# A change to a kernel

A Trainium2 kernel in raw Bass. Each change is traced through the code before it is run; then its result is given, and at the end why.

## The inputs

From the reference program:

~~~python
kernel_name = 'mk_prb_d1_jaxref_r2_6b548a'
_drawn_inputs = setup_inputs
def setup_inputs(seed: int=0):
    np.random.seed(seed)
    _w = jnp.asarray
    def _L0_attn_setup():
        import jax, jax.numpy as jnp
        import numpy as np
        N, B, C = (144, 64, 512)
        H = 16
        P_PER_TASK = 4
        NUM_TASKS = 7
        def _prompt_mask(n, p, num_tasks, dtype):
            P = (num_tasks + 1) * p
            r = jnp.arange(n)[:, None]
            c = jnp.arange(n)[None, :]
            blocked = (c < P) & ~((r < P) & (r >= c // p * p))
            return jnp.where(blocked, -jnp.inf, 0.0).astype(dtype)
        key = jax.random.key(seed)
        k1, k2, k3 = jax.random.split(key, 3)
        x = jax.random.normal(k1, (N, B, C), dtype=jnp.float32)
        Wqkv = jax.random.normal(k2, (3 * C, C), dtype=jnp.float32) * 0.02
        bqkv = jnp.zeros((3 * C,), dtype=jnp.float32)
        Wproj = jax.random.normal(k3, (C, C), dtype=jnp.float32) * 0.02
        bproj = jnp.zeros((C,), dtype=jnp.float32)
        return {'x': x, 'Wqkv': Wqkv, 'bqkv': bqkv, 'Wproj': Wproj, 'bproj': bproj}
    _L0_attn_in = _L0_attn_setup()
    def _L0_ffn_setup():
        import jax, jax.numpy as jnp
        import numpy as np
        FP8_MAX = 448.0
        SCALE = 1.0
        _FP8_DTYPE = getattr(jnp, 'float8_e4m3fn', jnp.float16)
        def quantize_e4m3(t, scale):
            return jnp.clip(t / scale, -FP8_MAX, FP8_MAX).astype(_FP8_DTYPE)
        key = jax.random.key(seed)
        kx, kw = jax.random.split(key)
        B, N, C, F = (8, 2048, 512, 512)
        x = jax.random.normal(kx, (B, N, C), dtype=jnp.float32)
        weight = jax.random.normal(kw, (F, C), dtype=jnp.float32) * 0.02
        bias = jnp.zeros((F,), dtype=jnp.float32)
        return {'x': x, 'weight': weight, 'bias': bias}
    _L0_ffn_in = _L0_ffn_setup()
    _d = {'L0_attn_x': _L0_attn_in['x'], 'L0_attn_Wqkv': _L0_attn_in['Wqkv'], 'L0_attn_bqkv': _L0_attn_in['bqkv'], 'L0_attn_Wproj': _L0_attn_in['Wproj'], 'L0_attn_bproj': _L0_attn_in['bproj'], 'L0_ffn_weight': _L0_ffn_in['weight'], 'L0_ffn_bias': _L0_ffn_in['bias']}
    _x0 = _d['L0_attn_x']
    _d['L0_attn_x'] = jax.random.normal(jax.random.fold_in(jax.random.key(seed), 1), (8, 2048, 512), dtype=_x0.dtype)
    del _x0
    return _d
def setup_inputs(seed=0):
    import zlib
    import numpy as np
    out = dict(_drawn_inputs(seed))
    spreads = {'L0_attn_bqkv': (0.0, 0.1), 'L0_attn_bproj': (0.0, 0.1), 'L0_ffn_bias': (0.0, 0.1)}
    factors = {}
    for name, (base, spread) in spreads.items():
        noise = np.random.default_rng([zlib.crc32(name.encode()), seed]).standard_normal(out[name].shape)
        drawn = base * np.exp(spread * noise) if base else spread * noise
        out[name] = jnp.asarray(drawn.astype(out[name].dtype))
    for name, factor in factors.items():
        out[name] = (out[name] * factor).astype(out[name].dtype)
    return out
~~~

## The kernel

This version passes the check below. Parts that the changes do not touch are left out, as marked.

~~~python
from contextlib import ExitStack
import concourse.bass as bass
from concourse import mybir
F32 = mybir.dt.float32
F16 = mybir.dt.float16
BF16 = mybir.dt.bfloat16
FP8 = mybir.dt.float8e4
I32 = mybir.dt.int32
ALU = mybir.AluOpType
ACT = mybir.ActivationFunctionType
AX_X = mybir.AxisListType.X
AX_XY = mybir.AxisListType.XY
P = 128
N = 8
B = 2048
C = 512
H = 16
D = C // H
KC = C // P
QKV = 3 * C
EPS = 1e-5
PROMPT = 4
TILES = N * B // P
PAIR = 2 * N
QUAD = 4 * C
# ... lines 26 to 28 left out
L_STATS, L_CENTRE, L_NORM, L_KV, L_Q, L_FIRST, L_QK, L_SHIFT, L_SOFT, L_PV, L_SUM, L_RES, L_SPLIT, L_LIN, L_PROJ = \
    1, 2, 3, 4, 5, 7, 8, 9, 10, 11, 12, 12, 13, 14, 15
XT, OT, PRODS = 4, 2, 4
def units_before(n):
    g, r = n // N, n % N
    return UNITS * g + r + max(0, r - 4)
def keys_of(n):
    return PROMPT if n % N < PROMPT else N
def key_units(n):
    return [(units_before(n) + q, 4 * q) for q in range(1 if n % N < PROMPT else 2)]
def heavy_count(i, n):
    return i * N + (n // N) * 4 + max(0, n % N - 3)
def last_unit(n):
    return units_before(n + 1) - 1
def tile_count(i, n):
    return i * PAIR + (n + 1)
def ring_count(i, n, size):
    return i * (PAIR // size) + n // size + 1
def unit_count(i, u):
    return i * (2 * UNITS) + (u + 1)
# ... lines 49 to 54 stand in the diff
    return isinstance(i, int) and (i, j) == (0, first_slot)
def run_slots(eng, slot):
    for j in range(PAIR):
        slot(0, j)
# ... lines 59 to 65 stand in the diff
    out_v = out.rearrange("n (i two b) c -> n i two b c", two=2, b=P)
    with ExitStack() as ctx:
# ... lines 68 to 71 left out
        def sem(name):
            return ctx.enter_context(nc.semaphore(name))
        wqkv_hi = sb("wqkv_hi", [P, KC, QKV], F16)
        wqkv_lo = sb("wqkv_lo", [P, KC, QKV], F16)
        wproj_hi = sb("wproj_hi", [P, KC, C], F16)
        wproj_lo = sb("wproj_lo", [P, KC, C], F16)
        wffn_q = sb("wffn_q", [P, KC, C], BF16)
        out_bias_rows = sb("out_bias_rows", [P, C], BF16)
        q_bias = sb("q_bias", [P, C], F32)
        k_bias = sb("k_bias", [P, C], F32)
        v_bias_col = sb("v_bias_col", [P, KC], F32)
        bqkv_nat = sb("bqkv_nat", [P, QKV // P], F32)
        ones = sb("ones", [P, P], BF16)
        ident = sb("ident", [P, P], F32)
        amax_part = sb("amax_part", [P, 4], F32)
# ... lines 87 to 92 left out
        exp_scale = sb("exp_scale", [P, 1], F32)
        out_scale = sb("out_scale", [P, 1], F32)
        out_unscale = sb("out_unscale", [P, 1], F32)
        minus_half = sb("minus_half", [P, 1], F32)
        xn = sb("xn", [P, 4, C], F32)
        xs = sb("xs", [P, 4, C], F32)
# ... lines 99 to 103 left out
        x16 = sb("x16", [P, 2, 2 * C], F16)
        x8 = sb("x8", [P, 2, C], FP8)
        xT = sb("xT", [P, XT, 2 * KC, P], F16)
        xT8 = sb("xT8", [P, PAIR, KC // 2, P], F16)
        kv = sb("kv", [P, 2 * 2 * N * C], F32)
        k_all = kv[:, 0:2 * N * C].rearrange("p (g m c) -> p g m c", g=2, m=N)
        v_all = kv[:, 2 * N * C:4 * N * C].rearrange("p (g c m) -> p g c m", g=2, m=N)
        linear16 = sb("linear16", [P, C], F16)
        prod_qk = sb("prod_qk", [P, 5, C], F32)
        q_first = sb("q_first", [P, C], F32)
        scores = sb("scores", [P, 2, H, N], F32)
        row_max = sb("row_max", [P, 2, H], F32)
        shifted = sb("shifted", [P, 2, H, N], F32)
        exps = sb("exps", [P, 4, H, N], F32)
        row_sum = sb("row_sum", [P, H], F32)
        inv_sum = sb("inv_sum", [P, 4, H], F32)
        probs = sb("probs", [P, 2, H, N], F32)
        prod_pv = sb("prod_pv", [P, PRODS, QUAD], F32)
        o_nat = sb("o_nat", [P, 2, C], F32)
        o16 = sb("o16", [P, 2, 2 * C], F16)
        oT = sb("oT", [P, OT, 2 * KC, P], F16)
        projected = sb("projected", [P, C], F32)
        k_ps, v_ps, lin_ps, proj_ps = (bank(n) for n in ("k_ps", "v_ps", "lin_ps", "proj_ps"))
        q_ps = tuple(bank(f"q_ps{k}") for k in range(4))
        wqk_nat = kv[:, 4096:8192].rearrange("p (j c) -> p j c", c=C)
        wv_nat = kv[:, 12288:14336].rearrange("p (j c) -> p j c", c=C)
        wproj_nat = kv[:, 14336:16384].rearrange("p (j c) -> p j c", c=C)
        wffn_nat, clipped = (prod_pv[:, k, :] for k in range(2))
# ... lines 132 to 134 left out
        bo_all, bffn_all = (prod_pv[:, 2, k * C:(k + 1) * C] for k in range(2))
# ... lines 136 to 142 left out
        wproj_loaded = sem("wproj_loaded")
        wffn_loaded = sem("wffn_loaded")
# ... lines 145 to 147 left out
        v_bias_loaded = sem("v_bias_loaded")
        out_biases_loaded = sem("out_biases_loaded")
# ... lines 150 to 179 left out
        x_loaded = [sem(f"x_loaded{k}") for k in range(4)]
        res_loaded = [sem(f"res_loaded{k}") for k in range(4)]
        y_stored = [sem(f"y_stored{k}") for k in range(4)]
        xT_moved = [sem(f"xT_moved{k}") for k in range(XT)]
        xT8_moved = [sem(f"xT8_moved{k}") for k in range(2)]
        oT_moved = [sem(f"oT_moved{k}") for k in range(OT)]
# ... lines 186 to 193 left out
        x_lo_ready = sem("x_lo_ready")
        k_preset, q_preset, proj_preset = (sem(n) for n in ("k_preset", "q_preset", "proj_preset"))
        q_summed, k_summed, v_summed, lin_summed = (
            sem(n) for n in ("q_summed", "k_summed", "v_summed", "lin_summed"))
        k_kept, v_kept, lin_rounded = (sem(n) for n in ("k_kept", "v_kept", "lin_rounded"))
        qk_multiplied = sem("qk_multiplied")
        q_copied = sem("q_copied")
        first_key_multiplied = sem("first_key_multiplied")
        qk_reduced = sem("qk_reduced")
        max_ready = sem("max_ready")
        shifted_ready = sem("shifted_ready")
        exps_ready = sem("exps_ready")
        sum_ready = sem("sum_ready")
        inv_ready = sem("inv_ready")
        probs_ready = sem("probs_ready")
        pv_multiplied = sem("pv_multiplied")
        pv_summed = sem("pv_summed")
        o_hi_ready = sem("o_hi_ready")
        o_lo_ready = sem("o_lo_ready")
# ... lines 213 to 218 stand in the diff
        PART_BANKS = (lin_ps, proj_ps, v_ps, q_ps[0], q_ps[1], q_ps[2], lin_ps, proj_ps,
                      q_ps[0], q_ps[1], q_ps[2], lin_ps, lin_ps, proj_ps, lin_ps, proj_ps)
# ... lines 221 to 231 left out
        def part_place(w):
            what, c = w // KC, w % KC
# ... lines 234 to 238 left out
        def _(sp):
            Wqkv_v = Wqkv.rearrange("(j p) c -> p j c", p=P)
            def load_x(i, n):
# ... lines 242 to 262 stand in the diff
                    after(sp, x_lo_ready, tile_count(i, n - 4))
                    load_x(i, n)
# ... lines 265 to 278 left out
                if live(i, j, L_NORM):
# ... lines 280 to 283 left out
                    sp.sem_inc(xT8_free_seen, 1)
                    sp.dma_start_transpose(xT8[:, n % PAIR, :, :],
                                           x8[:, n % 2, :].bitcast(F16)).then_inc(xT8_moved[n % 2], 16)
                    after(sp, x_lo_ready, tile_count(i, n))
                    sp.sem_inc(x_lo_seen, 1)
# ... lines 289 to 294 stand in the diff
                        sp.dma_start_transpose(wffn_q[:, :, o * P:(o + 1) * P],
                                               wffn_16[:, o * C:(o + 1) * C]).then_inc(wffn_transposed, 16)
                if live(i, j, L_PROJ):
                    n = j - L_PROJ
# ... lines 299 to 305 stand in the diff
        def _(pool):
            nc.gpsimd.memset(ident[:, :], 0.0).then_inc(consts_set, 1)
# ... lines 308 to 329 left out
            def scale_bias(b, loaded, what, ready):
                pool.wait_ge(scales_ready, SCALE_OF[what] + 1)
                pool.wait_ge(loaded, 16)
                nc.gpsimd.tensor_scalar(b[:, :], b[:, :], scale_at(what), 1.0, ALU.mult, ALU.mult).then_inc(ready, 1)
            def scale_out_biases():
                pool.wait_ge(scales_ready, 3)
                pool.wait_ge(out_biases_loaded, 32)
                nc.gpsimd.tensor_tensor(bo_all, bo_all, bffn_all, ALU.add).then_inc(bias_steps, 1)
# ... lines 338 to 343 stand in the diff
                o = prod_pv[:, u % PRODS, :].rearrange("p (h d m) -> p h d m", d=D, m=4)
                after(pool, probs_ready, tile_count(i, n))
                after(pool, v_kept, tile_count(i, N * (n // N) + m0 + 3))
                after(pool, pv_summed, unit_count(i, u - PRODS))
                nc.gpsimd.tensor_tensor(o, v, p, ALU.mult).then_inc(pv_multiplied, 1)
            def slot(i, j):
# ... lines 350 to 355 left out
                if at(i, j, 9):
                    pool.wait_ge(out_bias_summed, 1)
                    split_into_rows(bo_all, out_bias_rows)
                if at(i, j, L_PV):
# ... lines 360 to 385 stand in the diff
                    after(pool, xn_ready, tile_count(i, n - 2))
                    nc.gpsimd.tensor_tensor(rstd[:, n % 2, :], var_eps[:, :], minus_half[:, :],
                                            ALU.pow).then_inc(rstd_ready, 1)
                if live(i, j, L_NORM):
                    n = j - L_NORM
                    after(pool, x_hi_q_ready, tile_count(i, n))
                    nc.gpsimd.tensor_tensor(x16[:, n % 2, C:2 * C], xn[:, n % 4, :], x16[:, n % 2, 0:C],
                                            ALU.subtract).then_inc(x_lo_ready, 1)
                if live(i, j, L_PV):
                    n = j - L_PV
# ... lines 396 to 414 stand in the diff
                for w in range(first, last):
                    hi, _, c, col, what = part_place(w)
                    act.wait_ge(scales_ready, SCALE_OF[what] + 1)
                    act.wait_ge(w_transposed, w + 1)
                    nc.scalar.activation(hi[:, c, col:col + 512], PART_BANKS[w][:, :], ACT.Copy,
                                         scale=scale_at(what)).then_inc(w_hi_ready, 1)
# ... lines 421 to 428 left out
            def slot(i, j):
# ... lines 430 to 516 left out
                if live(i, j, L_KV):
                    n = j - L_KV
                    g = n // N
# ... lines 520 to 526 stand in the diff
                for w in range(first, last):
                    what, c = w // KC, w % KC
                    if w % KC == 0:
                        pe.wait_ge(w_loaded[what], 16)
# ... lines 531 to 540 left out
            def turn_tops(s):
                parts = (0, 1) if s == 0 else (s + 1,)
                pe.wait_ge(amax_parts, parts[-1] + 1)
                for a, part in enumerate(parts):
                    last_one = nc.tensor.transpose(TOP_BANKS[s][0:1, a * P:(a + 1) * P], amax_part[:, part:part + 1],
                                                   ident[:, :])
                last_one.then_inc(amax_turned, 1)
            def spread_scale(s):
                pe.wait_ge(scale_row_ready, s + 1)
                nc.tensor.matmul(TOP_BANKS[s][:, 2 * P:2 * P + 2], ones[0:1, :], scale_row16[:, :], start=True,
                                 stop=True).then_inc(scale_spread, 1)
# ... lines 552 to 570 left out
            def slot(i, j):
# ... lines 572 to 596 left out
                if live(i, j, L_LIN):
                    n = j - L_LIN
                    x8_pairs = xT8[:, n % PAIR, :, :].bitcast(FP8).rearrange("p j (t e) -> p j t e", e=2)
                    for c in range(KC):
                        last = nc.tensor.matmul(lin_ps[:, :], x8_pairs[:, c // 2, :, c % 2], wffn_q[:, c, :],
                                                start=c == 0, stop=c == KC - 1)
                    last.then_inc(lin_summed, 1)
                if live(i, j, L_KV):
                    n = j - L_KV
                    t = xT[:, n % XT, :, :]
                    after(pe, xT_moved[n % XT], 16 * ring_count(i, n, XT))
# ... lines 608 to 623 stand in the diff
                    split_products(q_ps[n % 4], xT[:, n % XT, :, :], wqkv_hi, wqkv_lo, 0,
                                   first=False).then_inc(q_summed, 1)
# ... lines 626 to 632 stand in the diff
                part = amax_part[:, what:what + 1]
                dve.wait_ge(w_loaded[what], 16)
                step = nc.vector.tensor_reduce(part, whole(what), AX_X, ALU.max, apply_absolute_value=True)
                if what in (VALUES, PROJ):
# ... lines 637 to 642 stand in the diff
                                            apply_absolute_value=True).then_inc(amax_steps, 1)
                dve.wait_ge(amax_steps, 2 if what == KEYS else 3)
                nc.vector.scalar_tensor_tensor(out=part, in0=bias_amax[:, :], scalar=1.0 / 256, in1=part,
                                               op0=ALU.mult, op1=ALU.max).then_inc(amax_parts, 1)
# ... lines 647 to 685 left out
            def scores_of_unit(i, n, u, m0):
                after(dve, q_summed, tile_count(i, n))
                after(dve, k_kept, tile_count(i, N * (n // N) + m0 + 3))
                after(dve, qk_reduced, unit_count(i, u - 1))
                shared = keys_of(n) == N and m0 == 0
                row, m1 = (0, m0 + 1) if shared else (1, m0)
                k = k_all[:, (n // N) % 2, m1:m0 + 4, :]
                qb = q_ps[n % 4][:, :].unsqueeze(1).broadcast_to([P, m0 + 4 - m1, C])
                nc.vector.tensor_tensor(prod_qk[:, 1:1 + m0 + 4 - m1, :], qb, k, ALU.mult).then_inc(qk_multiplied, 1)
                after(dve, qk_multiplied, unit_count(i, u))
                if shared:
                    after(dve, first_key_multiplied, heavy_count(i, n))
                after(dve, shifted_ready, tile_count(i, n - 2))
# ... lines 699 to 710 stand in the diff
                if at(i, j, 4):
                    low_parts(KC, 2 * KC)
                    largest_of_rows(QUERIES)
                    scale_of(1)
                if at(i, j, 5):
# ... lines 716 to 723 stand in the diff
                                            ALU.max).then_inc(wffn_clipped, 1)
                    nc.vector.tensor_scalar(half_w, wffn_nat, 0.5, FP8_MAX / 2, ALU.mult, ALU.min).then_inc(wffn_halved, 1)
# ... lines 726 to 763 left out
                if live(i, j, L_SUM):
                    n = j - L_SUM
                    units = len(key_units(n))
                    place = units_before(n) % PRODS
# ... lines 768 to 774 left out
                    nc.vector.bn_aggr(mean_var[:, n % 2, :], stats[:, :]).then_inc(mean_var_ready, 1)
                if live(i, j, L_QK):
# ... lines 777 to 799 stand in the diff
    import concourse.bacc as bacc
# ... lines 801 to 812 left out
~~~

## The check

Each version is built for the chip and then run in the instruction-level simulator with its race detector on. The run must end, and the outputs must be finite and agree with the reference within bounds. A version can fail by a data race, a semaphore race, a deadlock, NaN or inf, wrong values, a read of memory that it has not written, or a refusal by the build. The simulator fills memory that was never written with NaN and refuses most reads of bytes that still belong to an earlier tile.

## Change 1, to the kernel above

~~~diff
--- before.py
+++ after.py
@@ -49,6 +49,18 @@
 def after(eng, sem, count):
     if not isinstance(count, int) or count > 0:
         eng.wait_ge(sem, count)
+ENDING = TILES + 5
+SUMMED = (TILES - 7, TILES - 6, TILES - 5, TILES - 3, TILES - 2, TILES - 1)
+SHARED = TILES - 3
+IN_TURN = (TILES - 9, TILES - 8, TILES - 7, TILES - 6, TILES - 5, TILES - 3, TILES - 2, TILES - 4, TILES - 1)
+FIRST_LATE = TILES - 8
+LATE_XS = TILES - 4
+def turn(t):
+    return IN_TURN[0] + 1 + IN_TURN.index(t)
+def late_turn(t):
+    return IN_TURN.index(t)
+def summed_turn(t):
+    return SUMMED.index(t) + 1
 def live(i, j, lag):
     return not isinstance(i, int) or 0 <= i * PAIR + j - lag < TILES
 def at(i, j, first_slot):
@@ -59,7 +71,7 @@
     for i in range(1, TILES // PAIR):
         for j in range(PAIR):
             slot(i, j)
-    for j in range(PAIR):
+    for j in range(ENDING - TILES):
         slot(TILES // PAIR, j)
 def attention_and_fp8_linear(nc, x, Wqkv, bqkv, Wproj, bproj, Wffn, bffn, out):
     x_v = x.rearrange("n (i two b) c -> n i two b c", two=2, b=P)
@@ -213,6 +225,27 @@
         proj_summed = sem("proj_summed")
         proj_scaled = sem("proj_scaled")
         y_ready = sem("y_ready")
+        o_turned_sum, late_hi_ready, o_rest_ready, late_lo_ready, minus_ident_ready = (
+            sem(n) for n in ("o_turned_sum", "late_hi_ready", "o_rest_ready", "late_lo_ready", "minus_ident_ready"))
+        late_shifted, late_p_ready, late_pv_multiplied, late_o_lo_ready, late_y_ready = (
+            sem(n) for n in ("late_shifted", "late_p_ready", "late_pv_multiplied", "late_o_lo_ready", "late_y_ready"))
+        def late_bank(t):
+            return {0: proj_ps, 1: q_ps[0], 2: q_ps[1], 3: q_ps[2]}[(late_turn(t) - 1) % 4] if t >= FIRST_LATE else proj_ps
+        def sum_bank(t):
+            return (k_ps, v_ps)[(summed_turn(t) - 1) % 2]
+        def late_oT(t):
+            return xT[:, t % XT, :, :] if t in SUMMED else oT[:, t % OT, :, :]
+        def late_xs(t):
+            return xn[:, t % 4, :] if t >= LATE_XS else xs[:, t % 4, :]
+        def late_products_place(t, q):
+            if t >= TILES - 2:
+                at = (0, 2 * N * C)[TILES - 1 - t] + q * QUAD
+                return kv[:, at:at + QUAD]
+            return prod_pv[:, (units_before(t) + q) % PRODS, :]
+        def second_p(t):
+            at = 4 * H * (t - SHARED)
+            return q_ps[3][:, at:at + 4 * H].rearrange("p (h m) -> p h m", m=4)
+        minus_ident = x16[:, 0, 0:P]
         banks = (lin_ps, proj_ps, k_ps, v_ps, *q_ps)
         KEYS, VALUES, QUERIES, PROJ = range(4)
         w_loaded = (wk_loaded, wv_loaded, wq_loaded, wproj_loaded)
@@ -242,21 +275,14 @@
                 sp.dma_start(xn[:, n % 4, :], x_v[n % N, i, n // N]).then_inc(x_loaded[n % 4], 16)
             sp.dma_start(wqk_nat[:, 0:KC], Wqkv_v[:, KC:2 * KC]).then_inc(wk_loaded, 16)
             load_x(0, 0)
+            load_x(0, 1)
             sp.dma_start(wv_nat, Wqkv_v[:, 2 * KC:3 * KC]).then_inc(wv_loaded, 16)
             sp.dma_start(bqkv_nat[:, :], bqkv.rearrange("(p j) -> p j", p=P)).then_inc(bqkv_loaded, 16)
-            load_x(0, 1)
             sp.dma_start(k_bias[:, :], bqkv[C:2 * C].partition_broadcast(P)).then_inc(bk_loaded, 16)
             sp.dma_start(wqk_nat[:, KC:2 * KC], Wqkv_v[:, 0:KC]).then_inc(wq_loaded, 16)
             load_x(0, 2)
             sp.dma_start(q_bias[:, :], bqkv[0:C].partition_broadcast(P)).then_inc(bq_loaded, 16)
             load_x(0, 3)
-            sp.dma_start(wproj_nat, Wproj.rearrange("(j p) c -> p j c", p=P)).then_inc(wproj_loaded, 16)
-            with nc.allow_non_contiguous_dma(reason="512 numbers, once"):
-                sp.dma_start(v_bias_col[:, :], bqkv[2 * C:3 * C].rearrange("(k p) -> p k", p=P)).then_inc(v_bias_loaded, 16)
-            sp.dma_start(bo_all, bproj.partition_broadcast(P)).then_inc(out_biases_loaded, 16)
-            sp.dma_start(bffn_all, bffn.partition_broadcast(P)).then_inc(out_biases_loaded, 16)
-            sp.dma_start(wffn_nat.rearrange("p (j c) -> p j c", c=C),
-                         Wffn.rearrange("(j p) c -> p j c", p=P)).then_inc(wffn_loaded, 16)
             def slot(i, j):
                 if live(i, j, 0) and i * PAIR + j >= 4:
                     n = j
@@ -289,6 +315,14 @@
                     after(sp, q_summed, tile_count(i, n - XT))
                     sp.sem_inc(xT_free_seen, 1)
                     sp.dma_start_transpose(xT[:, n % XT, :, :], x16[:, n % 2, :]).then_inc(xT_moved[n % XT], 16)
+                if at(i, j, L_KV):
+                    sp.dma_start(wproj_nat, Wproj.rearrange("(j p) c -> p j c", p=P)).then_inc(wproj_loaded, 16)
+                    with nc.allow_non_contiguous_dma(reason="512 numbers, once"):
+                        sp.dma_start(v_bias_col[:, :], bqkv[2 * C:3 * C].rearrange("(k p) -> p k", p=P)).then_inc(v_bias_loaded, 16)
+                    sp.dma_start(bo_all, bproj.partition_broadcast(P)).then_inc(out_biases_loaded, 16)
+                    sp.dma_start(bffn_all, bffn.partition_broadcast(P)).then_inc(out_biases_loaded, 16)
+                    sp.dma_start(wffn_nat.rearrange("p (j c) -> p j c", c=C),
+                                 Wffn.rearrange("(j p) c -> p j c", p=P)).then_inc(wffn_loaded, 16)
                 if at(i, j, 8):
                     sp.wait_ge(wffn_joined, 2)
                     for o in range(KC):
@@ -299,7 +333,36 @@
                     after(sp, y_ready, tile_count(i, n))
                     sp.dma_start(out_v[n % N, i + n // PAIR, (n // N) % 2],
                                  xs[:, n % 4, :]).then_inc(y_stored[n % 4], 16)
+            def ending():
+                sp.wait_ge(x_lo_ready, TILES)
+                for t in range(LATE_XS, TILES):
+                    sp.dma_start(xn[:, t % 4, :], x_v[t % N, t // PAIR, (t // N) % 2]).then_inc(x_loaded[t % 4], 16)
+                def load_residual(t):
+                    sp.wait_ge(y_stored[t % 4], 16 * (ring_count(0, t, 4) - 1))
+                    sp.dma_start(xs[:, t % 4, :], x_v[t % N, t // PAIR, (t // N) % 2]).then_inc(res_loaded[t % 4], 16)
+                def store(t):
+                    if t >= FIRST_LATE:
+                        sp.wait_ge(late_y_ready, late_turn(t))
+                    else:
+                        sp.wait_ge(y_ready, t + 1)
+                    sp.dma_start(out_v[t % N, t // PAIR, (t // N) % 2], late_xs(t)).then_inc(y_stored[t % 4], 16)
+                def turn_o(t, count, sem_lo):
+                    sp.wait_ge(sem_lo, count)
+                    sp.wait_ge(proj_summed, t - OT + 1)
+                    sp.dma_start_transpose(oT[:, t % OT, :, :], o16[:, t % 2, :]).then_inc(oT_moved[t % OT], 16)
+                load_residual(TILES - 7)
+                turn_o(TILES - 8, TILES - 7, o_lo_ready)
+                store(TILES - 10)
+                load_residual(TILES - 6)
+                store(TILES - 9)
+                load_residual(TILES - 5)
+                store(TILES - 8)
+                store(TILES - 7)
+                turn_o(TILES - 4, 1, late_o_lo_ready)
+                for t in IN_TURN[3:]:
+                    store(t)
             run_slots(sp, slot)
+            ending()
             for k in range(4):
                 sp.wait_ge(y_stored[k], 16 * (TILES // 4))
         @block.gpsimd
@@ -338,6 +401,34 @@
                 pool.wait_ge(bias_steps, 1)
                 nc.gpsimd.tensor_scalar(bo_all, bo_all, out_unscale[:, 0:1], 1.0, ALU.mult,
                                         ALU.mult).then_inc(out_biases_scaled, 1)
+            def probabilities(i, n, keys):
+                after(pool, inv_ready, tile_count(i, n))
+                after(pool, pv_multiplied, unit_count(i, last_unit(n - 2)))
+                nc.gpsimd.tensor_tensor(probs[:, n % 2, :, 0:keys], exps[:, n % 4, :, 0:keys],
+                                        inv_sum[:, n % 4, :].unsqueeze(2).broadcast_to([P, H, keys]),
+                                        ALU.mult).then_inc(probs_ready, 1)
+            def shift(i, n):
+                keys = keys_of(n)
+                after(pool, max_ready, tile_count(i, n))
+                after(pool, exps_ready, tile_count(i, n - 2))
+                nc.gpsimd.tensor_tensor(shifted[:, n % 2, :, 0:keys], scores[:, n % 2, :, 0:keys],
+                                        row_max[:, n % 2, :].unsqueeze(2).broadcast_to([P, H, keys]),
+                                        ALU.subtract).then_inc(shifted_ready, 1)
+            def low_half_of_o(i, n):
+                after(pool, o_hi_ready, tile_count(i, n))
+                nc.gpsimd.tensor_tensor(o16[:, n % 2, C:2 * C], o_nat[:, n % 2, :], o16[:, n % 2, 0:C],
+                                        ALU.subtract).then_inc(o_lo_ready, 1)
+            def first_key(i, n):
+                after(pool, q_copied, heavy_count(i, n))
+                after(pool, k_kept, tile_count(i, N * (n // N)))
+                after(pool, qk_reduced, unit_count(i, units_before(n - 1)))
+                nc.gpsimd.tensor_tensor(prod_qk[:, 0, :], q_first[:, :], k_all[:, (n // N) % 2, 0, :],
+                                        ALU.mult).then_inc(first_key_multiplied, 1)
+            def add_residual(i, n):
+                after(pool, proj_scaled, tile_count(i, n))
+                after(pool, res_loaded[n % 4], 16 * ring_count(i, n, 4))
+                nc.gpsimd.tensor_tensor(xs[:, n % 4, :], xs[:, n % 4, :], projected[:, :],
+                                        ALU.add).then_inc(y_ready, 1)
             def products(i, n, u, m0):
                 v = v_all[:, (n // N) % 2, :, m0:m0 + 4].rearrange("p (h d) m -> p h d m", d=D)
                 p = probs[:, n % 2, :, m0:m0 + 4].unsqueeze(2).broadcast_to([P, H, D, 4])
@@ -360,26 +451,12 @@
                     pool.wait_ge(wffn_transposed, 16 * KC)
                 if live(i, j, L_PV):
                     n = j - L_PV
-                    keys = keys_of(n)
-                    after(pool, inv_ready, tile_count(i, n))
-                    after(pool, pv_multiplied, unit_count(i, last_unit(n - 2)))
-                    nc.gpsimd.tensor_tensor(probs[:, n % 2, :, 0:keys], exps[:, n % 4, :, 0:keys],
-                                            inv_sum[:, n % 4, :].unsqueeze(2).broadcast_to([P, H, keys]),
-                                            ALU.mult).then_inc(probs_ready, 1)
+                    probabilities(i, n, keys_of(n))
                     products(i, n, *key_units(n)[0])
                 if live(i, j, L_SHIFT):
-                    n = j - L_SHIFT
-                    keys = keys_of(n)
-                    after(pool, max_ready, tile_count(i, n))
-                    after(pool, exps_ready, tile_count(i, n - 2))
-                    nc.gpsimd.tensor_tensor(shifted[:, n % 2, :, 0:keys], scores[:, n % 2, :, 0:keys],
-                                            row_max[:, n % 2, :].unsqueeze(2).broadcast_to([P, H, keys]),
-                                            ALU.subtract).then_inc(shifted_ready, 1)
+                    shift(i, j - L_SHIFT)
                 if live(i, j, L_SPLIT):
-                    n = j - L_SPLIT
-                    after(pool, o_hi_ready, tile_count(i, n))
-                    nc.gpsimd.tensor_tensor(o16[:, n % 2, C:2 * C], o_nat[:, n % 2, :], o16[:, n % 2, 0:C],
-                                            ALU.subtract).then_inc(o_lo_ready, 1)
+                    low_half_of_o(i, j - L_SPLIT)
                 if live(i, j, L_CENTRE):
                     n = j - L_CENTRE
                     after(pool, var_ready, tile_count(i, n))
@@ -396,19 +473,56 @@
                     for unit in key_units(n)[1:]:
                         products(i, n, *unit)
                 if live(i, j, L_FIRST) and keys_of(j - L_FIRST) == N:
-                    n = j - L_FIRST
-                    after(pool, q_copied, heavy_count(i, n))
-                    after(pool, k_kept, tile_count(i, N * (n // N)))
-                    after(pool, qk_reduced, unit_count(i, units_before(n - 1)))
-                    nc.gpsimd.tensor_tensor(prod_qk[:, 0, :], q_first[:, :], k_all[:, (n // N) % 2, 0, :],
-                                            ALU.mult).then_inc(first_key_multiplied, 1)
+                    first_key(i, j - L_FIRST)
                 if live(i, j, L_PROJ):
-                    n = j - L_PROJ
-                    after(pool, proj_scaled, tile_count(i, n))
-                    after(pool, res_loaded[n % 4], 16 * ring_count(i, n, 4))
-                    nc.gpsimd.tensor_tensor(xs[:, n % 4, :], xs[:, n % 4, :], projected[:, :],
-                                            ALU.add).then_inc(y_ready, 1)
+                    add_residual(i, j - L_PROJ)
+            def late_products(t, q):
+                u = units_before(t) + q
+                v = v_all[:, (t // N) % 2, :, 4 * q:4 * q + 4].rearrange("p (h d) m -> p h d m", d=D)
+                p = probs[:, t % 2, :, 4 * q:4 * q + 4].unsqueeze(2).broadcast_to([P, H, D, 4])
+                o = late_products_place(t, q).rearrange("p (h d m) -> p h d m", d=D, m=4)
+                pool.wait_ge(probs_ready, t + 1)
+                pool.wait_ge(v_kept, TILES)
+                if t >= TILES - 2:
+                    pool.wait_ge(qk_multiplied, units_before(TILES - N))
+                    pool.wait_ge(first_key_multiplied, heavy_count(0, TILES - N - 1))
+                    pool.wait_ge(pv_multiplied, units_before(TILES - N))
+                elif u - PRODS < units_before(SUMMED[0]):
+                    pool.wait_ge(pv_summed, u - PRODS + 1)
+                else:
+                    pool.wait_ge(o_turned_sum, u - PRODS - units_before(SUMMED[0]) + 1)
+                nc.gpsimd.tensor_tensor(o, v, p, ALU.mult).then_inc(pv_multiplied, 1)
+            def ending():
+                t = TILES - 6
+                probabilities(0, t, PROMPT)
+                late_products(t, 0)
+                shift(0, t + 2)
+                low_half_of_o(0, t - 2)
+                first_key(0, t + 4)
+                add_residual(0, t - 4)
+                t = TILES - 5
+                probabilities(0, t, PROMPT)
+                late_products(t, 0)
+                shift(0, t + 2)
+                first_key(0, t + 4)
+                add_residual(0, t - 4)
+                t = TILES - 4
+                probabilities(0, t, N)
+                late_products(t, 0)
+                shift(0, t + 2)
+                late_products(t, 1)
+                t = TILES - 3
+                probabilities(0, t, PROMPT)
+                late_products(t, 0)
+                t = TILES - 2
+                probabilities(0, t, PROMPT)
+                late_products(t, 0)
+                t = TILES - 1
+                pool.wait_ge(pv_multiplied, units_before(TILES - 3) + 1)
+                probabilities(0, t, PROMPT)
+                late_products(t, 0)
             run_slots(pool, slot)
+            ending()
         @block.scalar
         def _(act):
             def high_parts(first, last):
@@ -520,7 +634,97 @@
                     after(act, v_summed, tile_count(i, n))
                     after(act, pv_multiplied, unit_count(i, UNITS * (g - 1) - 1))
                     nc.scalar.activation(v_all[:, g % 2, :, n % N], v_ps[:, :], ACT.Copy).then_inc(v_kept, 1)
+            def exponentials(t, shifted_sem, count):
+                keys = keys_of(t)
+                act.wait_ge(shifted_sem, count)
+                act.wait_ge(probs_ready, t - 4 + 1)
+                nc.scalar.activation(exps[:, t % 4, :, 0:keys], shifted[:, t % 2, :, 0:keys], ACT.Exp,
+                                     scale=exp_scale[:, 0:1]).then_inc(exps_ready, 1)
+            def copy_query(t):
+                act.wait_ge(q_summed, t + 1)
+                act.wait_ge(first_key_multiplied, heavy_count(0, t - 1))
+                nc.scalar.activation(q_first[:, :], q_ps[t % 4][:, :], ACT.Copy).then_inc(q_copied, 1)
+            def split_o(t, summed):
+                act.wait_ge(pv_summed, summed)
+                act.wait_ge(oT_moved[t % OT], 16 * (t // OT) if t < SUMMED[0] else 16 * (t // OT - 1))
+                nc.scalar.activation(o16[:, t % 2, 0:C], o_nat[:, t % 2, :], ACT.Copy).then_inc(o_hi_ready, 1)
+            def scale_projected(t):
+                act.wait_ge(proj_summed, t + 1)
+                act.wait_ge(y_ready, t)
+                nc.scalar.activation(projected[:, :], proj_ps[:, :], ACT.Copy,
+                                     scale=out_scale[:, 0:1]).then_inc(proj_scaled, 1)
+            def round_linear(t):
+                act.wait_ge(lin_summed, turn(t))
+                act.wait_ge(proj_preset, turn(t) - 1)
+                nc.scalar.activation(linear16[:, :], lin_ps[:, :], ACT.Copy).then_inc(lin_rounded, 1)
+            def preset_late(t):
+                act.wait_ge(lin_rounded, turn(t))
+                if t <= FIRST_LATE:
+                    act.wait_ge(proj_scaled, t)
+                elif late_turn(t) <= 4:
+                    act.wait_ge(qk_multiplied, units_before(TILES - 4 + late_turn(t) - 1))
+                else:
+                    act.wait_ge(late_y_ready, late_turn(t) - 4)
+                nc.scalar.activation(late_bank(t)[:, :], linear16[:, :], ACT.Copy,
+                                     scale=out_unscale[:, 0:1]).then_inc(proj_preset, 1)
+            def high_of_turned(t):
+                act.wait_ge(o_turned_sum, summed_turn(t))
+                act.wait_ge(q_summed, TILES)
+                if t - XT in SUMMED:
+                    act.wait_ge(proj_summed, turn(t - XT))
+                nc.scalar.activation(late_oT(t)[:, 0:KC, :].rearrange("p c b -> p (c b)"), sum_bank(t)[:, :],
+                                     ACT.Copy).then_inc(late_hi_ready, 1)
+            def low_of_turned(t):
+                act.wait_ge(o_rest_ready, summed_turn(t))
+                nc.scalar.activation(late_oT(t)[:, KC:2 * KC, :].rearrange("p c b -> p (c b)"), sum_bank(t)[:, :],
+                                     ACT.Copy).then_inc(late_lo_ready, 1)
+            def ending():
+                t = TILES
+                exponentials(t - 5, shifted_ready, t - 4)
+                copy_query(t - 2)
+                split_o(t - 8, units_before(t - 7))
+                act.wait_ge(xT_moved[(t - 2) % XT], 16 * ring_count(0, t - 2, XT))
+                nc.scalar.activation(minus_ident, ident[:, :], ACT.Copy, scale=-1.0).then_inc(minus_ident_ready, 1)
+                round_linear(t - 9)
+                scale_projected(t - 10)
+                preset_late(t - 9)
+                high_of_turned(t - 7)
+                exponentials(t - 4, shifted_ready, t - 3)
+                round_linear(t - 8)
+                scale_projected(t - 9)
+                preset_late(t - 8)
+                low_of_turned(t - 7)
+                copy_query(t - 1)
+                high_of_turned(t - 6)
+                round_linear(t - 7)
+                preset_late(t - 7)
+                exponentials(t - 3, shifted_ready, t - 2)
+                low_of_turned(t - 6)
+                round_linear(t - 6)
+                preset_late(t - 6)
+                high_of_turned(t - 5)
+                round_linear(t - 5)
+                preset_late(t - 5)
+                low_of_turned(t - 5)
+                exponentials(t - 2, shifted_ready, t - 1)
+                round_linear(t - 3)
+                exponentials(t - 1, late_shifted, 1)
+                preset_late(t - 3)
+                high_of_turned(t - 3)
+                split_o(t - 4, units_before(t - 7) + 2)
+                low_of_turned(t - 3)
+                round_linear(t - 2)
+                preset_late(t - 2)
+                high_of_turned(t - 2)
+                low_of_turned(t - 2)
+                round_linear(t - 4)
+                preset_late(t - 4)
+                high_of_turned(t - 1)
+                round_linear(t - 1)
+                preset_late(t - 1)
+                low_of_turned(t - 1)
             run_slots(act, slot)
+            ending()
         @block.tensor
         def _(pe):
             def turn_parts(first, last):
@@ -608,16 +812,15 @@
                     after(pe, k_preset, tile_count(i, n))
                     split_products(k_ps, t, wqkv_hi, wqkv_lo, C, first=False).then_inc(k_summed, 1)
                     if at(i, j, L_KV):
+                        turn_tops(1)
                         turn_parts(2 * KC, 3 * KC)
-                        turn_tops(1)
                         pe.wait_ge(w_ready, 2 * KC)
+                        spread_scale(1)
                     if at(i, j, L_Q):
                         pe.wait_ge(w_ready, 3 * KC)
                         open_banks(*q_ps)
                     after(pe, v_kept, tile_count(i, n - 1))
                     split_products(v_ps, t, wqkv_hi, wqkv_lo, 2 * C).then_inc(v_summed, 1)
-                    if at(i, j, L_KV):
-                        spread_scale(1)
                 if live(i, j, L_Q):
                     n = j - L_Q
                     after(pe, q_preset, tile_count(i, n))
@@ -626,7 +829,94 @@
                 if at(i, j, L_Q):
                     turn_tops(2)
                     spread_scale(2)
+            def late_linear(t):
+                pe.wait_ge(xT8_moved[t % 2], 16 * ring_count(0, t, 2))
+                pe.wait_ge(lin_rounded, turn(t) - 1)
+                x8_pairs = xT8[:, t % PAIR, :, :].bitcast(FP8).rearrange("p j (t e) -> p j t e", e=2)
+                for c in range(KC):
+                    last = nc.tensor.matmul(lin_ps[:, :], x8_pairs[:, c // 2, :, c % 2], wffn_q[:, c, :],
+                                            start=c == 0, stop=c == KC - 1)
+                last.then_inc(lin_summed, 1)
+            def sum_unit(t, q):
+                if q == 1:
+                    pe.wait_ge(late_pv_multiplied, t - SHARED + 1)
+                else:
+                    pe.wait_ge(pv_multiplied, units_before(min(t, SHARED)) + max(t - SHARED, 0) + 1)
+                    if summed_turn(t) > 2:
+                        pe.wait_ge(late_lo_ready, summed_turn(t) - 2)
+                    else:
+                        pe.wait_ge(k_kept, TILES)
+                        pe.wait_ge(v_kept, TILES)
+                units = len(key_units(t))
+                of_key = late_products_place(t, q).rearrange("p (c m) -> p m c", m=4)
+                for c in range(KC):
+                    for m in range(4):
+                        last = nc.tensor.matmul(sum_bank(t)[:, c * P:(c + 1) * P], of_key[:, m, c * P:(c + 1) * P],
+                                                ident[:, :], start=q == 0 and c == 0 and m == 0, stop=False,
+                                                is_transpose=True, skip_group_check=True)
+                if q == units - 1:
+                    last.then_inc(o_turned_sum, 1)
+            def rest(t):
+                pe.wait_ge(minus_ident_ready, 1)
+                pe.wait_ge(late_hi_ready, summed_turn(t))
+                nc.tensor.matmul(sum_bank(t)[:, :], minus_ident, late_oT(t)[:, 0:KC, :].rearrange("p c b -> p (c b)"),
+                                 start=False, stop=True, skip_group_check=True).then_inc(o_rest_ready, 1)
+            def late_projection(t):
+                acc = proj_ps if t < IN_TURN[0] else late_bank(t)
+                o = late_oT(t)
+                pe.wait_ge(proj_preset, t + 1 if t < IN_TURN[0] else turn(t))
+                nc.tensor.matmul(acc[:, :], ones[:, :], out_bias_rows[:, :], start=False, stop=False,
+                                 skip_group_check=True)
+                if t not in SUMMED:
+                    pe.wait_ge(oT_moved[t % OT], 16 * (ring_count(0, t, OT) if t < SUMMED[0] else t // OT))
+                for c in range(KC):
+                    for w in (wproj_hi, wproj_lo):
+                        nc.tensor.matmul(acc[:, :], o[:, c, :], w[:, c, 0:C], start=False, stop=False,
+                                         skip_group_check=True)
+                if t in SUMMED:
+                    pe.wait_ge(late_lo_ready, summed_turn(t))
+                for c in range(KC):
+                    last = nc.tensor.matmul(acc[:, :], o[:, KC + c, :], wproj_hi[:, c, 0:C], start=False,
+                                            stop=c == KC - 1, skip_group_check=True)
+                last.then_inc(proj_summed, 1)
+            def ending():
+                t = TILES
+                late_linear(t - 9)
+                late_projection(t - 10)
+                sum_unit(t - 7, 0)
+                late_linear(t - 8)
+                late_projection(t - 9)
+                rest(t - 7)
+                sum_unit(t - 6, 0)
+                late_linear(t - 7)
+                late_projection(t - 8)
+                rest(t - 6)
+                late_projection(t - 7)
+                late_linear(t - 6)
+                sum_unit(t - 5, 0)
+                late_projection(t - 6)
+                late_linear(t - 5)
+                rest(t - 5)
+                late_projection(t - 5)
+                late_linear(t - 3)
+                sum_unit(t - 3, 0)
+                sum_unit(t - 3, 1)
+                rest(t - 3)
+                late_linear(t - 2)
+                late_projection(t - 3)
+                sum_unit(t - 2, 0)
+                sum_unit(t - 2, 1)
+                rest(t - 2)
+                late_linear(t - 4)
+                sum_unit(t - 1, 0)
+                late_projection(t - 2)
+                sum_unit(t - 1, 1)
+                rest(t - 1)
+                late_linear(t - 1)
+                late_projection(t - 4)
+                late_projection(t - 1)
             run_slots(pe, slot)
+            ending()
         @block.vector
         def _(dve):
             def largest_of_rows(what):
@@ -637,6 +927,10 @@
                     step.then_inc(amax_parts, 1)
                     return
                 step.then_inc(amax_steps, 1)
+                if what == QUERIES:
+                    largest_with_bias(what)
+            def largest_with_bias(what):
+                part = amax_part[:, what:what + 1]
                 if what == KEYS:
                     dve.wait_ge(bqkv_loaded, 16)
                     nc.vector.tensor_reduce(bias_amax[:, :], bqkv_nat[:, :], AX_X, ALU.max,
@@ -699,12 +993,24 @@
                 nc.vector.tensor_reduce(scores[:, n % 2, :, m0:m0 + 4].rearrange("p h m -> p m h"),
                                         prod_qk[:, row:row + 4, :].rearrange("p m (h d) -> p m h d", d=D), AX_X,
                                         ALU.add).then_inc(qk_reduced, 1)
+            def softmax_sum(i, n):
+                keys = keys_of(n)
+                after(dve, exps_ready, tile_count(i, n))
+                after(dve, inv_ready, tile_count(i, n - 1))
+                nc.vector.tensor_reduce(row_sum[:, :], exps[:, n % 4, :, 0:keys], AX_X, ALU.add).then_inc(sum_ready, 1)
+                after(dve, sum_ready, tile_count(i, n))
+                after(dve, probs_ready, tile_count(i, n - 4))
+                nc.vector.reciprocal(inv_sum[:, n % 4, :], row_sum[:, :]).then_inc(inv_ready, 1)
+            def largest_scores(i, n):
+                after(dve, qk_reduced, unit_count(i, last_unit(n)))
+                nc.vector.tensor_reduce(row_max[:, n % 2, :], scores[:, n % 2, :, 0:keys_of(n)], AX_X,
+                                        ALU.max).then_inc(max_ready, 1)
             def slot(i, j):
                 if at(i, j, L_STATS):
                     largest_of_rows(KEYS)
-                if at(i, j, 2):
+                if at(i, j, 3):
                     largest_of_rows(VALUES)
-                if at(i, j, 3):
+                    largest_with_bias(KEYS)
                     scale_of(0)
                     keep_scale(0)
                     low_parts(0, KC)
@@ -716,8 +1022,8 @@
                     keep_scale(1)
                     low_parts(2 * KC, 3 * KC)
                     largest_of_rows(PROJ)
+                if at(i, j, 6):
                     scale_of(2)
-                if at(i, j, 6):
                     keep_scale(2)
                     dve.wait_ge(wffn_loaded, 16)
                     nc.vector.tensor_scalar(clipped, wffn_nat, CHIP_FP8_MAX, -CHIP_FP8_MAX, ALU.min,
@@ -777,23 +1083,76 @@
                     n = j - L_QK
                     scores_of_unit(i, n, *key_units(n)[0])
                 if live(i, j, L_SOFT):
-                    n = j - L_SOFT
-                    keys = keys_of(n)
-                    after(dve, exps_ready, tile_count(i, n))
-                    after(dve, inv_ready, tile_count(i, n - 1))
-                    nc.vector.tensor_reduce(row_sum[:, :], exps[:, n % 4, :, 0:keys], AX_X, ALU.add).then_inc(sum_ready, 1)
-                    after(dve, sum_ready, tile_count(i, n))
-                    after(dve, probs_ready, tile_count(i, n - 4))
-                    nc.vector.reciprocal(inv_sum[:, n % 4, :], row_sum[:, :]).then_inc(inv_ready, 1)
+                    softmax_sum(i, j - L_SOFT)
                 if live(i, j, L_QK):
                     n = j - L_QK
                     keys = keys_of(n)
                     for u, m0 in key_units(n)[1:]:
                         scores_of_unit(i, n, u, m0)
-                    after(dve, qk_reduced, unit_count(i, last_unit(n)))
-                    nc.vector.tensor_reduce(row_max[:, n % 2, :], scores[:, n % 2, :, 0:keys], AX_X,
-                                            ALU.max).then_inc(max_ready, 1)
+                    largest_scores(i, n)
+            def second_probabilities(t):
+                dve.wait_ge(inv_ready, t + 1)
+                dve.wait_ge(qk_multiplied, units_before(TILES))
+                nc.vector.tensor_tensor(second_p(t), exps[:, t % 4, :, 4:N],
+                                        inv_sum[:, t % 4, :].unsqueeze(2).broadcast_to([P, H, 4]),
+                                        ALU.mult).then_inc(late_p_ready, 1)
+            def second_products(t):
+                v = v_all[:, (t // N) % 2, :, 4:N].rearrange("p (h d) m -> p h d m", d=D)
+                p = second_p(t).unsqueeze(2).broadcast_to([P, H, D, 4])
+                o = late_products_place(t, 1).rearrange("p (h d m) -> p h d m", d=D, m=4)
+                dve.wait_ge(late_p_ready, t - SHARED + 1)
+                dve.wait_ge(v_kept, TILES)
+                if t >= TILES - 2:
+                    dve.wait_ge(first_key_multiplied, heavy_count(0, TILES - N - 1))
+                    dve.wait_ge(pv_multiplied, units_before(TILES - N))
+                else:
+                    dve.wait_ge(o_turned_sum, summed_turn(TILES - 5))
+                nc.vector.tensor_tensor(o, v, p, ALU.mult).then_inc(late_pv_multiplied, 1)
+            def late_sum(t):
+                dve.wait_ge(proj_summed, turn(t))
+                if t >= LATE_XS:
+                    dve.wait_ge(x_loaded[t % 4], 16 * (TILES // 4 + 1))
+                else:
+                    dve.wait_ge(res_loaded[t % 4], 16 * ring_count(0, t, 4))
+                nc.vector.scalar_tensor_tensor(out=late_xs(t), in0=late_bank(t)[:, :], scalar=out_scale[:, 0:1],
+                                               in1=late_xs(t), op0=ALU.mult, op1=ALU.add).then_inc(late_y_ready, 1)
+            def ending():
+                for t in range(TILES - 3, TILES):
+                    dve.wait_ge(q_copied, heavy_count(0, t))
+                    scores_of_unit(0, t, *key_units(t)[0])
+                    softmax_sum(0, t - 2)
+                    scores_of_unit(0, t, *key_units(t)[1])
+                    largest_scores(0, t)
+                t = TILES - 1
+                dve.wait_ge(max_ready, TILES)
+                dve.wait_ge(exps_ready, t - 1)
+                nc.vector.tensor_tensor(shifted[:, t % 2, :, :], scores[:, t % 2, :, :],
+                                        row_max[:, t % 2, :].unsqueeze(2).broadcast_to([P, H, N]),
+                                        ALU.subtract).then_inc(late_shifted, 1)
+                softmax_sum(0, t - 1)
+                second_probabilities(t - 2)
+                second_products(t - 2)
+                late_sum(t - 7)
+                softmax_sum(0, t)
+                t = TILES - 4
+                dve.wait_ge(pv_multiplied, units_before(t + 1))
+                dve.wait_ge(o_lo_ready, TILES - 7)
+                place = units_before(t) % PRODS
+                nc.vector.tensor_reduce(o_nat[:, t % 2, :],
+                                        prod_pv[:, place:place + 2, :].rearrange("p q (c m) -> p c q m", m=4),
+                                        AX_XY, ALU.add).then_inc(pv_summed, 2)
+                late_sum(TILES - 7)
+                second_probabilities(TILES - 2)
+                second_products(TILES - 2)
+                dve.wait_ge(o_hi_ready, TILES - 6)
+                nc.vector.tensor_tensor(o16[:, t % 2, C:2 * C], o_nat[:, t % 2, :], o16[:, t % 2, 0:C],
+                                        ALU.subtract).then_inc(late_o_lo_ready, 1)
+                second_probabilities(TILES - 1)
+                second_products(TILES - 1)
+                for t in IN_TURN[3:]:
+                    late_sum(t)
             run_slots(dve, slot)
+            ending()
 _INS = ['L0_attn_x', 'L0_attn_Wqkv', 'L0_attn_bqkv', 'L0_attn_Wproj', 'L0_attn_bproj', 'L0_ffn_weight', 'L0_ffn_bias']
 def kernel(**inputs):
     import numpy as np
~~~

### Trace

1. Hunks in order.
- Helpers: with `TILES`=128, `ENDING`=133, `SUMMED`=(121,122,123,125,126,127), `IN_TURN`=(119,120,121,122,123,125,126,124,127).
- `run_slots`: the last round keeps slots 128..132.
- New semaphores, and new uses of `q_ps`, `k_ps`, `v_ps`, `xT`, `xn`, `kv`, `x16`.
- SP: `load_x(0, 1)` earlier; projection, ffn and output-bias loads moved to slot 4; `ending()` for loads, stores and turns.
- Pool: blocks become functions; `late_products`; ending.
- ACT: presets, hi/lo halves, `minus_ident`; ending.
- PE: `turn_tops(1)` and `spread_scale(1)` earlier; transposing sums; ending.
- DVE: key maximum split, VALUES at slot 3, `scale_of(2)` at slot 6; ending.

2. Does every tile keep every stage? Slot 132 reaches q 127, first key 125, scores 124, shift 123, softmax 122, PV 121, sum 120, split 119, linear 118, projection 117. Pool then does PV 122..127, shifts 124..126 and first keys 126,127; DVE does scores 125..127, softmax 123..127 and `late_shifted` for 127. PE starts at linear 119 and projection 118. Nothing is skipped or repeated.

3. Unit numbers: 121→181, 122→182, 123→183, 124→184,185, 125→186,187, 126→188,189, 127→190,191. Pool increments `pv_multiplied` to 182 at 121, then 183, 184, 185, 186, and 187, 188, 189 for the first halves of 125..127. `sum_unit` waits `units_before(min(t, SHARED)) + max(t - SHARED, 0) + 1`: 182, 183, 184, 187, 188, 189. These agree. Second halves wait for `late_pv_multiplied` 1, 2, 3.

4. Ring places in `prod_pv`: unit 182 waits `pv_summed`≥179, 183 waits 180, 184 waits 181; tile 120 brings 181. Unit 185 replaces tile 121 and waits `o_turned_sum`≥1; 186 replaces 122 and waits 2; 187, on DVE, replaces 123 and waits 3. Each overwrite follows its reader.

5. Do 126 and 127 overwrite live `kv`? 126 uses 8192..12287 (v, g=0), 127 uses 0..4095 (k, g=0). Group 15 is g=1. Waits `qk_multiplied`≥180, `first_key_multiplied` through tile 119 and `pv_multiplied`≥180 retire group 14. DVE's halves come after `qk_multiplied`≥192 in `second_probabilities`. Closed.

6. Could `probabilities(0, 127)` hang? It waits `pv_multiplied`≥`unit_count(last_unit(125))`=188, although Pool no longer makes all of 125's units. Pool's product for 126 makes 188 before it. The data need is only 125's first half, at 187. It passes.

7. Banks. `late_bank`: 120 `proj_ps`, 121 `q_ps[0]`, 122 `q_ps[1]`, 123 `q_ps[2]`, 125 `proj_ps`, 126 `q_ps[0]`, 124 `q_ps[1]`, 127 `q_ps[2]`. Presets of 121..123 wait `qk_multiplied` 186, 188, 190, which retire 124, 125, 126. The DVE scores wait for `q_copied`, so the ACT copies have ended too. Later presets wait `late_y_ready` 1..4, exactly the previous user of each bank. `second_p` uses `q_ps[3]` only after all 192 multiplies.

8. Sum banks alternate `k_ps`, `v_ps`. First uses wait `k_kept` and `v_kept` 128; later ones wait `late_lo_ready`≥turn-2. ACT reads hi, PE's `rest` waits `late_hi_ready`, ACT's low read waits `o_rest_ready`. No two engines overlap in a bank.

9. Do the sums add? The first transpose has start=True; other columns find cleared bits and overwrite, then m=1..3 have start=False. The Trainium skill's PSUM page denies accumulation to 1- and 2-byte transposes and says an fp32 transpose sets its bits; these operands and outputs are fp32. The layout `p (c m) -> p m c` gives feature × token, as `late_oT` needs. `minus_ident` times hi then leaves sum−hi. Accumulation by a 4-byte transpose is not stated outright, so some doubt remains about it.

10. `minus_ident` overwrites `x16` slot 0 after `xT_moved[2]`≥16·32, so tile 126 has been turned. Its writer ACT signals PE. `late_oT` reuses `xT` after `q_summed`≥128; 125..127 reuse the places of 121..123 after `proj_summed` 122..124. These waits match the projection order 119,120,121,122,123,125,126,124,127.

11. SP and `oT`: 120 waits `proj_summed`≥119 and is move 61 on ring 0; 124 is move 62, and `t // OT`=62. `split_o(124)` waits 61 moves, protecting `o16[0]`. `o_nat[0]` waits `o_lo_ready`≥121. `o_hi_ready` 122 comes from 120 then 124. The tile 124 sum makes `pv_summed` 183, the count awaited.

12. Residuals: 121, 122, 123 wait for 30 stores on their rings (117, 118, 119), all issued earlier. 124..127 reload `xn` after `x_lo_ready` 128; DVE waits 16·33. Other `xn` readers are in omitted lines; `x_lo` waits `x_hi_q_ready`. Each ring ends with 32 stores.

13. Deadlock walk. Preset 119 lets projection 119 run; hi 121, rest 121, low 121 follow. `copy_query(127)` follows first key 126, which needs `qk_reduced` 187 from scores 125. First key 127 needs `qk_reduced` 189 from scores 126. Exp 125 needs Pool's shift 125 and maxima 126. Exp 126 precedes softmax 126, and `late_shifted` is issued before softmax 126, so exp 127 runs. Preset 125 waits `late_y_ready` 1; DVE reaches `late_sum(120)` after product 125, needing only `o_turned_sum` 3. `split_o(124)` waits on DVE after softmax 127, already supplied by exp 127. Preset 124 needs `late_sum(122)`, after `o_hi_ready` 122. Linear 127 follows rest 127, whose hi ACT has already issued. No cycle.

14. Prologue counts. VALUES now brings `amax_parts` to 1, KEYS to 2; `turn_tops(0)` waits 2 for both. QUERIES makes 3, PROJ 4. `amax_steps` is KEYS reduce 1, bias 2, QUERIES 3, matching the waits. SP's slot 4 loads precede DVE's slot 5 `largest_of_rows(PROJ)`. PE's `spread_scale(2)` waits into DVE slot 6, which uses what PE's `turn_tops(2)` already issued.

15. `turn_tops(1)` now precedes `turn_parts(2 * KC, 3 * KC)`. It needs `amax_parts` 3, after DVE's VALUES low parts, supplied by earlier turns. `TOP_BANKS` and the guards in `turn_parts` are left out, so a bank overlap with parts 8..11 cannot be settled. The omitted Pool and ACT slot positions likewise leave the moved loads partly unseen.

16. Operands: `second_products` has one PSUM input; Pool touches only SBUF; ACT and DVE write PSUM as F32; PE's late operands are matching F16 or matching F32. No refusal follows.

17. No fault was found. The riskiest new access is the transposing sum into `k_ps` and `v_ps`, closed in order by `pe.wait_ge(late_lo_ready, summed_turn(t) - 2)` and in value by the fp32 bits; after it, the unseen `TOP_BANKS`. Forecast: it passes.

Verdict before the run: it passes the check (chance of passing: 77 in 100).

### Result

The version passed the check.

## Why change 1 passed

A near version failed with a data race:

~~~text
PsumBankConflict: PSUM bank conflict (core 0): DVE READ(q_ps1) and the earlier Activation READ(q_ps1) both use PSUM bank 5, partitions 0-31, and nothing orders them: the earlier instruction is Activation instruction #1952 and engine DVE is only synchronized with Activation instructions through #1951.
Prior Instruction I-11040 : ACT Activation wait:S[first_key_multiplied]>=61 out=[dt.float32@q_first_set:[[512, 128], [1, 512]]] in=[dt.float32@q_ps1_set:[[512, 128], [1, 512]], 0, 1, 0] func=ActivationFunctionType.Copy  update:S[q_copied]++1
[cut]
~~~

From that version to this one:

~~~diff
--- before.py
+++ after.py
@@ -1119,4 +1119,5 @@
             def ending():
                 for t in range(TILES - 3, TILES):
+                    dve.wait_ge(q_copied, heavy_count(0, t))
                     scores_of_unit(0, t, *key_units(t)[0])
                     softmax_sum(0, t - 2)
~~~

The weak place is `q_ps[125 % 4]`. ACT's query copy and DVE's `scores_of_unit` for tile 125 both only read it, but the PSUM page states that ScalarE-read with VectorE-read on one bank and quadrant also collides. The rule comes from that page, and the message applies it.

Inside `scores_of_unit` the DVE multiply waits for `q_summed` and `k_kept`. Its wait for `first_key_multiplied`, which would imply the copy, stands after that multiply. The ending therefore needs `dve.wait_ge(q_copied, heavy_count(0, t))`: 62, 63 and 64 for tiles 125, 126 and 127.

The near version lacks exactly that line. Its message names the ACT copy into `q_first`, waiting for `first_key_multiplied`>=61, which is `heavy_count(0, 124)`, so this is tile 125's copy. DVE had synchronized only through Activation instruction #1951, while the copy is #1952. The DVE instruction is not named in full; it is likely tile 125's first multiply. The added wait orders the two reads. What ordered this pair in the ordinary slots of the earlier kernel cannot be settled from the printed lines.

On a chip. No chip run of this version is shown, and a pass in the simulator leaves that open.

The trace in hindsight. The forecast was right. Step 7 decided it, with "The DVE scores wait for `q_copied`", though it used this to clear bank reuse by presets and never examined the two reads as a pair. Its sentence also covers tile 124, whose scores run in an ordinary slot where no printed DVE line waits for `q_copied`.

Step 13 is false in "needing only `o_turned_sum` 3": product 125 also waits for `late_p_ready` 1 and `v_kept` 128. Its "maxima 126" holds only as the count `max_ready` 126, which is tile 125's maxima; exp 125 does not need those of tile 126. Step 16 is false in "matching F16 or matching F32": `late_linear` multiplies FP8 `x8_pairs` by BF16 `wffn_q`, and the bias matmul uses BF16.

Step 15 rested on left-out `TOP_BANKS` and guards, as did part of step 12 for other `xn` readers. The pass settles these, and step 9's accumulating transposes, for the simulator only.

To carry over. When a pipeline's tail is rewritten as a separate sequence, check each PSUM bank that ACT and DVE both read: two reads on one bank and quadrant need an order too, and a wait placed after the read does not give it.
